# A change to a kernel

A Trainium2 kernel in Tile. Each change is traced through the code before it is run; then its result is given, and at the end why.

## The inputs

From the reference program:

~~~python
kernel_name = 'mk_xattn_ffn_d1_seqx_r4_7d5f06'
~~~

The reference program's inputs, by name, type and shape:

~~~text
x: float32 [32, 256, 256]
ctx_1024: float32 [32, 256, 256]
mask_BxS2_bf0: bool [32, 256]
L0_xattn_Wq: float32 [256, 1024]
L0_xattn_Wk: float32 [256, 1024]
L0_xattn_Wv: float32 [256, 1024]
L0_xattn_Wo: float32 [1024, 256]
L0_xattn_bo: float32 [256]
L0_ffn_router_w: float32 [32, 256]
L0_ffn_router_b: float32 [32]
L0_ffn_weights1: float32 [32, 256, 64]
L0_ffn_bias1: float32 [32, 64]
L0_ffn_weights2: float32 [32, 64, 256]
L0_ffn_bias2: float32 [32, 256]
~~~

## The kernel

This version passes the check below.

~~~python
from contextlib import ExitStack
import concourse.bass as bass
import concourse.tile as tile
from concourse import mybir
from concourse.masks import make_identity
from concourse._compat import with_exitstack
F32 = mybir.dt.float32
F32R = mybir.dt.float32r
BF16 = mybir.dt.bfloat16
I32 = mybir.dt.int32
U8 = mybir.dt.uint8
AF = mybir.ActivationFunctionType
ALU = mybir.AluOpType
AX = mybir.AxisListType
P = 128
NEG = -1.0e30
EPS = 1e-5
NONE = 1 << 20
PLAN = (26, 5)
@with_exitstack
def xattn_moe_kernel(ctx, tc, x, cxT, mask, wq, wk, wv, wo, bo, rwT_in, rb, w1, b1T_in, w2, b2, wtab, out, plan=None):
    nc = tc.nc
    B, N, D = x.shape
    INNER = wq.shape[1]
    DH = 64
    NPAIR = INNER // (2 * DH)
    NT = N // P
    ND = D // P
    SCALE = DH ** -0.5
    SW = P + N
    G = B * NPAIR
    E, _, H = w1.shape
    NE2 = E // 2
    SUB = 64
    NCOL = wtab.shape[2]
    plan = PLAN if plan is None else plan
    cp = ctx.enter_context(tc.tile_pool(name="const", bufs=1))
    one = ctx.enter_context(tc.tile_pool(name="one", bufs=1))
    two = ctx.enter_context(tc.tile_pool(name="two", bufs=2))
    three = ctx.enter_context(tc.tile_pool(name="three", bufs=3))
    small = ctx.enter_context(tc.tile_pool(name="small", bufs=3))
    ps_s = ctx.enter_context(tc.tile_pool(name="ps_s", bufs=1, space=bass.MemoryType.PSUM))
    ps_t = ctx.enter_context(tc.tile_pool(name="ps_t", bufs=2, space=bass.MemoryType.PSUM))
    ps_m = ctx.enter_context(tc.tile_pool(name="ps_m", bufs=4, space=bass.MemoryType.PSUM))
    def psm(name):
        return ps_m.tile([P, 512], F32, tag="mm", name=name)
    def pst(name):
        return ps_t.tile([P, 512], F32, tag="t", name=name)
    st = [dict() for _ in range(B)]
    todo = []
    crowded = []
    def f32(ap):
        return ap.bitcast(F32)
    def load_x(b):
        s = st[b]
        s["x"] = two.tile([P, NT, D], F32, tag="x", name=f"x_{b}", bufs=3)
        nc.sync.dma_start(out=s["x"], in_=x[b].rearrange("(t p) d -> p t d", p=P))
        s["m"] = two.tile([P, N], U8, tag="m", name=f"m_{b}", bufs=3)
        nc.sync.dma_start(out=s["m"], in_=mask[b : b + 1, :].to_broadcast([P, N]))
    def load_c(b):
        s = st[b]
        s["c"] = one.tile([P, ND, N], F32, tag="xn", name=f"c_{b}")
        nc.sync.dma_start(out=s["c"], in_=cxT[b].rearrange("(c p) n -> p c n", p=P))
    load_x(0)
    load_c(0)
    def halves(name, cols):
        return (
            cp.tile([P, cols[0], cols[1]], F32R, name=f"{name}_hi", tag=f"{name}_hi"),
            cp.tile([P, cols[0], cols[1]], F32R, name=f"{name}_lo", tag=f"{name}_lo"),
        )
    wqh, wql = halves("wq", (ND, INNER))
    wkh, wkl = halves("wk", (ND, INNER))
    wvh, wvl = halves("wv", (ND, INNER))
    woh, wol = halves("wo", (NPAIR, D))
    stage = []
    def load_piece(src, hi, lo):
        raw = two.tile([P, 512], F32, tag="xx", name="raw")
        nc.sync.dma_start(out=raw.rearrange("p (a b) -> p a b", a=src.shape[1]), in_=src)
        stage.append((raw.rearrange("p (a b) -> p a b", a=src.shape[1]), hi, lo))
    def split_piece():
        raw, hi, lo = stage.pop(0)
        nc.scalar.copy(hi, raw)
        nc.vector.tensor_tensor(lo, raw, f32(hi), ALU.subtract)
    def weight_in(w, hi, lo, f0, f1):
        src = w.rearrange("(c p) f -> p c f", p=P)
        for f in range(f0, f1, 256):
            load_piece(src[:, :, f : f + 256], hi[:, :, f : f + 256], lo[:, :, f : f + 256])
            split_piece()
    ident = cp.tile([P, P], F32, name="ident")
    make_identity(nc, ident)
    causal = cp.tile([P, SW], F32, name="causal")
    nc.gpsimd.memset(causal, 0.0)
    nc.gpsimd.affine_select(
        out=causal[:, :P], in_=causal[:, :P], compare_op=ALU.is_ge, fill=NEG,
        base=0, pattern=[[-1, P]], channel_multiplier=1,
    )
    nc.gpsimd.affine_select(
        out=causal[:, P:], in_=causal[:, P:], compare_op=ALU.is_ge, fill=NEG,
        base=P, pattern=[[-1, N]], channel_multiplier=1,
    )
    iota = cp.tile([P, P], F32, name="iota")
    nc.gpsimd.iota(iota, pattern=[[1, P]], base=0, channel_multiplier=0, allow_small_or_imprecise_dtypes=True)
    iotac2 = cp.tile([P, 2], F32, name="iotac")
    nc.gpsimd.iota(iotac2, pattern=[[0, 2]], base=0, channel_multiplier=1, allow_small_or_imprecise_dtypes=True)
    iotac = iotac2[:, :1]
    NKB = 2
    kls = []
    for k in range(NKB):
        t = cp.tile([P, 2, N], F32R, name=f"kl{k}")
        nc.gpsimd.memset(f32(t), 0.0)
        kls.append(t)
    pTs = []
    for k in range(2):
        t = cp.tile([P, 2, SW + 1], F32, name=f"pT{k}")
        nc.gpsimd.memset(t[:, :, SW : SW + 1], 1.0)
        pTs.append(t)
    bo_sb = cp.tile([P, D], F32, name="bo_sb")
    nc.scalar.dma_start(out=bo_sb, in_=bo.rearrange("(o d) -> o d", o=1).to_broadcast([P, D]))
    rwT = cp.tile([P, ND, E], F32, name="rwT")
    nc.scalar.dma_start(out=rwT, in_=rwT_in)
    rb_sb = cp.tile([E, 1], F32, name="rb_sb")
    nc.scalar.dma_start(out=rb_sb, in_=rb.rearrange("(e o) -> e o", o=1))
    iom = cp.tile([P, E], F32, name="iom")
    nc.gpsimd.iota(iom, pattern=[[1, E]], base=-1000, channel_multiplier=0, allow_small_or_imprecise_dtypes=True)
    before = cp.tile([P, P], BF16, name="before")
    nc.gpsimd.memset(before, 1.0)
    nc.gpsimd.affine_select(
        out=before, in_=before, compare_op=ALU.is_gt, fill=0.0,
        base=0, pattern=[[1, P]], channel_multiplier=-1,
    )
    ones_bf = cp.tile([P, P], BF16, name="ones_bf")
    nc.gpsimd.memset(ones_bf, 1.0)
    ids_all = cp.tile([P, B * NT], I32, name="ids_all")
    nc.gpsimd.iota(ids_all, pattern=[[P, B * NT]], base=0, channel_multiplier=1)
    class Group:
        pass
    groups = []
    row0 = 0
    dram = ctx.enter_context(tc.tile_pool(name="dram", bufs=1, space=bass.MemoryType.DRAM))
    none = two.tile([P, 512], I32, tag="xx", name="none")
    nc.gpsimd.memset(none, NONE)
    for k, nrow in enumerate(plan):
        q = Group()
        q.k, q.row0, q.nrow = k, row0, nrow
        q.tok = nrow * N
        q.nsub = q.tok // SUB + E - 1
        q.nsub += q.nsub % 2
        q.nu = q.nsub // 2
        q.nblk = E * q.tok // SUB
        nrows = -(-(q.nblk + q.nsub) * SUB // (P * 512)) * P * 512 // SUB
        q.ids = dram.tile([nrows, SUB], I32, name=f"ids{k}")
        flat = q.ids.rearrange("(a p r) c -> a p (r c)", p=P, r=512 // SUB)
        for a in range(flat.shape[0]):
            nc.gpsimd.dma_start(out=flat[a], in_=none)
        q.xs = dram.tile([q.tok, 2 * D], F32, name=f"xs{k}")
        q.base = cp.tile([P, E], F32, name=f"base{k}")
        nc.gpsimd.iota(q.base, pattern=[[q.tok, E]], base=0, channel_multiplier=0, allow_small_or_imprecise_dtypes=True)
        q.cnt = q.base
        groups.append(q)
        row0 += nrow
    NXG = 5
    xgs, hhs = [], []
    for k in range(NXG):
        t = cp.tile([P, 2 * D], F32, name=f"xg{k}")
        nc.gpsimd.memset(t, 0.0)
        xgs.append(t)
    for k in range(2):
        t = cp.tile([H + 1, 2, SUB], F32, name=f"hh{k}")
        nc.gpsimd.memset(t, 1.0)
        hhs.append(t)
    def group_of(b):
        for q in groups:
            if q.row0 <= b < q.row0 + q.nrow:
                return q
        return None
    def norms(todo):
        n = len(todo) * NT
        mv = small.tile([P, n, 2], F32, tag="mv", name="mv")
        for k, (b, src) in enumerate(todo):
            for t in range(NT):
                bs = small.tile([P, nc.vector.BN_STATS_DIM], F32, tag="bs", name="bs")
                nc.vector.bn_stats(bs, st[b][src][:, t, :])
                yield
                nc.vector.bn_aggr(mv[:, k * NT + t, :], bs)
                yield
        v = small.tile([P, n], F32, tag="nv", name="nv")
        nc.vector.tensor_scalar(v, mv[:, :, 1], EPS, None, ALU.add)
        yield
        y = small.tile([P, n], F32, tag="ny", name="ny")
        yi = small.tile([P, n], I32, tag="nyi", name="nyi")
        nc.vector.tensor_scalar(yi, v.bitcast(I32), 1, None, ALU.logical_shift_right)
        yield
        nc.vector.tensor_scalar(y.bitcast(I32), yi, -1, 0x5F3759DF, ALU.mult, ALU.add)
        h = small.tile([P, n], F32, tag="nh", name="nh")
        nc.vector.tensor_scalar(h, v, -0.5, None, ALU.mult)
        yield
        for _ in range(3):
            q = small.tile([P, n], F32, tag="nq", name="nq")
            nc.vector.tensor_tensor(q, y, y, ALU.mult)
            yield
            nc.vector.tensor_tensor(q, q, h, ALU.mult)
            yield
            y2 = small.tile([P, n], F32, tag="ny", name="ny2")
            nc.vector.scalar_tensor_tensor(y2, q, 1.5, y, op0=ALU.add, op1=ALU.mult)
            y = y2
            yield
        for k, (b, src) in enumerate(todo):
            st[b]["norm", src] = (mv[:, k * NT : (k + 1) * NT, :], y[:, k * NT : (k + 1) * NT])
    chains = {}
    def fill():
        for key in list(chains):
            try:
                next(chains[key])
                return
            except StopIteration:
                del chains[key]
    def finish_chain(key):
        for _ in chains.pop(key, ()):
            pass
    def normalise(b, src, dst):
        mv, rs = st[b].pop(("norm", src))
        for t in range(NT):
            nc.vector.tensor_scalar(
                dst[:, t, :], st[b][src][:, t, :], mv[:, t, 0:1], rs[:, t : t + 1], ALU.subtract, ALU.mult
            )
    def masks(b):
        s = st[b]
        s["madd"] = two.tile([P, SW], F32, tag="madd", name=f"madd_{b}")
        nc.vector.scalar_tensor_tensor(
            s["madd"][:, :P], s["m"][:, :P], NEG, causal[:, :P], op0=ALU.mult, op1=ALU.min
        )
        nc.vector.scalar_tensor_tensor(
            s["madd"][:, P:], s["m"], NEG, causal[:, P:], op0=ALU.mult, op1=ALU.min
        )
    def blinds(b):
        s = st[b]
        cand = one.tile([P, P], F32, tag="cand", name=f"cand_{b}")
        nc.vector.scalar_tensor_tensor(cand, s["m"][:, :P], 1000.0, iota, op0=ALU.mult, op1=ALU.add)
        yield
        first = two.tile([P, 1], F32, tag="first", name=f"first_{b}")
        nc.vector.tensor_reduce(first, cand, AX.X, ALU.min)
        yield
        s["blindT"] = two.tile([P, P], F32, tag="blindT", name=f"blindT_{b}")
        nc.vector.tensor_scalar(s["blindT"], iota, first, 1.0 / N, ALU.is_lt, ALU.mult)
        s["blind"] = two.tile([P, 2], F32, tag="blind", name=f"blind_{b}")
        nc.vector.tensor_scalar(s["blind"], iotac2, first, float(N - P), ALU.is_lt, ALU.mult)
    def split_ctx(b):
        s = st[b]
        s["ch"] = two.tile([P, ND, N], F32R, tag="ch", name=f"ch_{b}")
        s["cl"] = two.tile([P, ND, N], F32R, tag="cl", name=f"cl_{b}")
        nc.scalar.copy(s["ch"], s["c"])
        nc.gpsimd.tensor_tensor(s["cl"], s["c"], f32(s["ch"]), ALU.subtract)
    def transposes(src, name):
        pt = psm(name)
        for c in range(ND):
            for t in range(NT):
                nc.tensor.transpose(
                    pt[:, c * N + t * P : c * N + (t + 1) * P], src[:, t, c * P : (c + 1) * P], ident
                )
        return pt
    def normal_x(b):
        st[b]["xn"] = one.tile([P, NT, D], F32, tag="xn", name=f"xn_{b}")
        normalise(b, "x", st[b]["xn"])
    def split_x(b):
        s = st[b]
        pt = transposes(s["xn"], f"xt_{b}")
        s["xh"] = two.tile([P, ND, N], F32R, tag="xh", name=f"xh_{b}")
        s["xl"] = two.tile([P, ND, N], F32R, tag="xl", name=f"xl_{b}")
        p3 = pt.rearrange("p (c n) -> p c n", c=ND)
        def after():
            nc.scalar.copy(s["xh"], p3)
            nc.vector.tensor_tensor(s["xl"], p3, f32(s["xh"]), ALU.subtract)
            nc.gpsimd.tensor_tensor(
                s["x"], s["x"], bo_sb.rearrange("p (o d) -> p o d", o=1).to_broadcast([P, NT, D]), ALU.add
            )
        return after
    def mm3(dst, terms):
        n = len(terms)
        for k, (l, r) in enumerate(terms):
            nc.tensor.matmul(dst, lhsT=l, rhs=r, start=(k == 0), stop=(k == n - 1))
    def proj(g):
        b, i = divmod(g, NPAIR)
        s = st[b]
        js = slice(i * P, (i + 1) * P)
        pp = psm(f"pp_{g}")
        for o, wh, wl, h, l in ((0, wqh, wql, "xh", "xl"), (N, wkh, wkl, "ch", "cl")):
            terms = []
            for c in range(ND):
                terms += [
                    (wh[:, c, js], s[h][:, c, :]), (wl[:, c, js], s[h][:, c, :]), (wh[:, c, js], s[l][:, c, :]),
                ]
            mm3(pp[:, o : o + N], terms)
        def after():
            qh = two.tile([P, N], F32R, tag="qh", name=f"qh_{g}")
            qs = two.tile([P, 2, N], F32R, tag="qs", name=f"qs_{g}")
            ks = two.tile([P, 2, N], F32R, tag="ks", name=f"ks_{g}")
            kl = kls[g % NKB]
            low, high = slice(0, DH), slice(DH, P)
            own, other = (low, high), (high, low)
            if not (todo or crowded):
                nc.scalar.copy(qh, pp[:, :N])
                for h in range(2):
                    nc.sync.dma_start(out=f32(qs[own[h], h, :]), in_=f32(qh[own[h], :]))
                for h in range(2):
                    nc.scalar.copy(ks[own[h], h, :], pp[own[h], N:])
                    nc.sync.dma_start(out=f32(ks[other[h], h, :]), in_=f32(ks[own[h], h, :]))
                ql = two.tile([P, N], F32R, tag="ql", name=f"ql_{g}")
                nc.vector.tensor_tensor(ql, pp[:, :N], f32(qh), ALU.subtract)
                for h in range(2):
                    nc.sync.dma_start(out=f32(qs[other[h], h, :]), in_=f32(ql[own[h], :]))
            else:
                for h in range(2):
                    nc.scalar.copy(ks[own[h], h, :], pp[own[h], N:])
                    nc.sync.dma_start(out=f32(ks[other[h], h, :]), in_=f32(ks[own[h], h, :]))
                for h in range(2):
                    nc.scalar.copy(qs[own[h], h, :], pp[own[h], :N])
                nc.scalar.copy(qh[:, :P], pp[:, :P])
                for h in range(2):
                    nc.vector.tensor_tensor(qs[other[h], h, :], pp[own[h], :N], f32(qs[own[h], h, :]), ALU.subtract)
            for h in range(2):
                nc.vector.tensor_tensor(kl[own[h], h, :], pp[own[h], N:], f32(ks[own[h], h, :]), ALU.subtract)
                fill()
            st[b]["q", i] = (qh, qs, ks)
        return after
    def vproj(b, t, g):
        s = st[b]
        if t == 0:
            s["v", g] = one.tile([P, NT, 512], F32, tag=f"v{g}", name=f"v_{b}_{g}")
        pv = psm(f"pv_{b}_{t}_{g}")
        fs = slice(g * 512, (g + 1) * 512)
        ts = slice(t * P, (t + 1) * P)
        terms = []
        for c in range(ND):
            h, l = s["ch"][:, c, ts], s["cl"][:, c, ts]
            terms += [(h, wvh[:, c, fs]), (h, wvl[:, c, fs]), (l, wvh[:, c, fs])]
        mm3(pv, terms)
        return lambda: nc.scalar.copy(s["v", g][:, t, :], pv)
    def scores(g):
        b, i = divmod(g, NPAIR)
        qx, qs, ks = st[b].pop(("q", i))
        kl = kls[g % NKB]
        s1 = ps_s.tile([P, 512], F32, tag="s1", name=f"s1_{g}").rearrange("p (h n) -> p h n", h=2)
        s0 = ps_s.tile([P, 512], F32, tag="s0", name=f"s0_{g}")[:, : 2 * P].rearrange("p (h n) -> p h n", h=2)
        for h in range(2):
            mm3(s1[:, h, :], [(qs[:, h, P:], ks[:, h, :]), (qs[:, h, P:], kl[:, h, :])])
        nc.tensor.matmul(s0, lhsT=qx[:, :P], rhs=kl[:, :, :P], start=True, stop=False, skip_group_check=True)
        for h in range(2):
            nc.tensor.matmul(
                s0[:, h, :], lhsT=qs[:, h, :P], rhs=ks[:, h, :P], start=False, stop=True, skip_group_check=True
            )
        return s0, s1
    def softmax(g, ss):
        b, i = divmod(g, NPAIR)
        s = st[b]
        neg = two.tile([P, 2, SW], F32, tag="neg", name=f"neg_{g}", bufs=4)
        pr = neg
        nm = small.tile([P, NT, 2], F32, tag="nm", name=f"nm_{g}")
        sm = small.tile([P, NT, 2], F32, tag="sm", name=f"sm_{g}")
        rc = small.tile([P, NT, 2], F32, tag="rc", name=f"rc_{g}")
        seg = (slice(0, P), slice(P, SW))
        for t in (1, 0):
            for h in range(2):
                nc.vector.tensor_tensor_reduce(
                    out=neg[:, h, seg[t]], in0=ss[t][:, h, :], in1=s["madd"][:, seg[t]],
                    scale=-SCALE, scalar=3.0e38, op0=ALU.add, op1=ALU.min,
                    accum_out=nm[:, t, h : h + 1],
                )
                nc.scalar.activation(
                    pr[:, h, seg[t]], neg[:, h, seg[t]], AF.Exp, scale=-1.0,
                    bias=nm[:, t, h : h + 1], accum_out=sm[:, t, h : h + 1],
                )
        def after():
            normal_p(g, neg, sm, rc)
        return after, neg
    def normal_p(g, pr, sm, rc):
        s = st[g // NPAIR]
        seg = (slice(0, P), slice(P, SW))
        nc.vector.tensor_tensor(sm[:, 0, :], sm[:, 0, :], s["blind"], ALU.add)
        fill()
        nc.vector.reciprocal(rc, sm)
        fill()
        pn = pr
        for t in (1, 0):
            if todo or crowded:
                for h in range(2):
                    nc.vector.tensor_scalar(pn[:, h, seg[t]], pr[:, h, seg[t]], rc[:, t, h : h + 1], None, ALU.mult)
            else:
                w = seg[t].stop - seg[t].start
                nc.gpsimd.tensor_tensor(
                    pn[:, :, seg[t]], pr[:, :, seg[t]],
                    rc[:, t, :].rearrange("p (h o) -> p h o", o=1).to_broadcast([P, 2, w]), ALU.mult,
                )
    def prob_t(g, pr):
        pT = pTs[g % 2]
        pts = []
        for h in range(2):
            pt = pst(f"t_{g}_{h}")
            for k in range(3):
                nc.tensor.transpose(pt[:, k * P : (k + 1) * P], pr[:, h, k * P : (k + 1) * P], ident)
            pts.append(pt)
        def after():
            for h in range(2):
                nc.scalar.copy(pT[:, h, :SW], pts[h][:, :SW])
        return after
    later = []
    def attend(g):
        b, i = divmod(g, NPAIR)
        s = st[b]
        pT = pTs[g % 2]
        po = psm(f"po_{g}")
        for t in range(NT):
            for h in range(2):
                nc.tensor.matmul(
                    po[h * DH : (h + 1) * DH, t * P : (N if t == 0 else N + 1)],
                    lhsT=s["v", i // 4][:, t, (2 * i + h) % 8 * DH : ((2 * i + h) % 8 + 1) * DH],
                    rhs=pT[:, h, (0 if t == 0 else N) : (N if t == 0 else SW + 1)],
                    start=(t == 0),
                    stop=(t == NT - 1),
                    skip_group_check=True,
                )
        def after():
            o = two.tile([P, N + 1], F32, tag="o0", name=f"o0_{g}")
            nc.scalar.copy(o, po[:, : N + 1])
            oh = one.tile([P, N], F32R, tag=f"oh{i}", name=f"oh_{g}")
            ol = one.tile([P, N], F32R, tag=f"ol{i}", name=f"ol_{g}")
            def rest():
                nc.vector.scalar_tensor_tensor(
                    o[:, :P], s["blindT"], o[:, N : N + 1], o[:, :P], op0=ALU.mult, op1=ALU.add
                )
                fill()
                nc.vector.tensor_copy(oh, o[:, :N])
                fill()
                nc.gpsimd.tensor_tensor(ol, o[:, :N], f32(oh), ALU.subtract)
            later.append(rest)
            s["o", i] = (oh, ol)
        return after
    def output(b, u):
        s = st[b]
        t, k = u % 2, u // 2
        if u == 0:
            s["pa"] = psm(f"pa_{b}")
            s["xx"] = two.tile([P, NT, 2 * D], F32, tag="xx", name=f"xx_{b}")
            s["x1n"], s["x1"] = s["xx"][:, :, :D], s["xx"][:, :, D:]
        ts = slice(t * P, (t + 1) * P)
        terms = []
        for i in range(4 * k, 4 * k + 4):
            terms += [(s["o", i][0][:, ts], w[:, i, :]) for w in (woh, wol)]
        for i in range(4 * k, 4 * k + 4):
            terms.append((s["o", i][1][:, ts], woh[:, i, :]))
        pa = s["pa"][:, t * D : (t + 1) * D]
        for n, (l, r) in enumerate(terms):
            nc.tensor.matmul(
                pa, lhsT=l, rhs=r, start=(u == 0 and n == 0), stop=(u >= 2 and n == len(terms) - 1),
                skip_group_check=True,
            )
        if u == 3:
            return lambda: nc.vector.tensor_tensor(
                s["x1"], s["pa"].rearrange("p (t d) -> p t d", t=NT), s["x"], ALU.add
            )
    def x1_transposed(b):
        s = st[b]
        pt = transposes(s["x1n"], f"x1t_{b}")
        s["x1T"] = one.tile([P, ND, N], F32, tag="xn", name=f"x1T_{b}")
        return lambda: nc.scalar.copy(s["x1T"].rearrange("p c n -> p (c n)"), pt)
    def router(b):
        s = st[b]
        pl = psm(f"pl_{b}")
        for c in range(ND):
            nc.tensor.matmul(pl[:E, :N], lhsT=rwT[:, c, :], rhs=s["x1T"][:, c, :], start=(c == 0), stop=(c == ND - 1))
        s["lt"] = one.tile([E, N], F32, tag="lt", name=f"lt_{b}")
        return lambda: nc.scalar.activation(s["lt"], pl[:E, :N], AF.Identity, bias=rb_sb)
    def choice(b):
        s = st[b]
        lt = s["lt"]
        pt = psm(f"lg_{b}")
        for t in range(NT):
            nc.tensor.transpose(pt[:, t * E : (t + 1) * E], lt[:, t * P : (t + 1) * P], ident[:E, :E])
        lg = pt[:, : NT * E].rearrange("p (t e) -> p t e", t=NT)
        def chain():
            mx = small.tile([P, NT], F32, tag="mx", name=f"mx_{b}")
            nc.vector.tensor_reduce(mx, lg, AX.X, ALU.max)
            yield
            cd = small.tile([P, NT, E], F32, tag="cd", name=f"cd_{b}")
            for t in range(NT):
                nc.vector.scalar_tensor_tensor(
                    cd[:, t, :], lg[:, t, :], mx[:, t : t + 1], iom, op0=ALU.is_equal, op1=ALU.mult
                )
            yield
            mi = small.tile([P, NT], F32, tag="mi", name=f"mi_{b}")
            nc.vector.tensor_reduce(mi, cd, AX.X, ALU.min)
            s["mi"] = mi
            yield
            if group_of(b) is not None:
                s["oneh"] = oh = small.tile([P, NT, E], BF16, tag="oh", name=f"oneh_{b}", bufs=2)
                for t in range(NT):
                    nc.vector.tensor_scalar(oh[:, t, :], iom, mi[:, t : t + 1], None, ALU.is_equal)
        return lambda: chains.__setitem__(("choice", b), chain())
    def keep(b):
        q = group_of(b)
        nc.sync.dma_start(
            out=q.xs[(b - q.row0) * N : (b - q.row0 + 1) * N, :].rearrange("(t p) d -> p t d", p=P), in_=st[b]["xx"]
        )
    def places(b):
        s = st[b]
        q = group_of(b)
        oh = s["oneh"]
        pk = psm(f"pk_{b}")
        nc.tensor.matmul(pk[:, : NT * E], lhsT=before, rhs=oh.rearrange("p t e -> p (t e)"), start=True, stop=False, skip_group_check=True)
        nc.tensor.matmul(pk[:, E : 2 * E], lhsT=ones_bf, rhs=oh[:, 0, :], start=False, stop=True, skip_group_check=True)
        nc.tensor.matmul(pk[:, 2 * E : 3 * E], lhsT=ones_bf, rhs=oh[:, 0, :], start=True, stop=False, skip_group_check=True)
        nc.tensor.matmul(pk[:, 2 * E : 3 * E], lhsT=ones_bf, rhs=oh[:, 1, :], start=False, stop=True, skip_group_check=True)
        def chain():
            cnt = two.tile([P, E], F32, tag=f"cnt{q.k}", name=f"cnt_{b}")
            at = small.tile([P, NT, E], F32, tag="at", name=f"at_{b}", bufs=2)
            nc.vector.tensor_tensor(
                at, pk[:, : NT * E].rearrange("p (t e) -> p t e", t=NT),
                q.cnt.rearrange("p (o e) -> p o e", o=1).to_broadcast([P, NT, E]), ALU.add,
            )
            nc.vector.tensor_tensor(cnt, pk[:, 2 * E : 3 * E], q.cnt, ALU.add)
            q.cnt = cnt
            yield
            nc.vector.tensor_tensor(at, at, oh, ALU.mult)
            yield
            to = small.tile([P, NT], F32, tag="to", name=f"to_{b}", bufs=2)
            nc.vector.tensor_reduce(to, at, AX.X, ALU.add)
            yield
            s["to"] = two.tile([P, NT], I32, tag="toi", name=f"toi_{b}")
            nc.vector.tensor_copy(s["to"], to)
        return lambda: chains.__setitem__(("places", b), chain())
    def put_ids(b, t):
        q = group_of(b)
        nc.gpsimd.indirect_dma_start(
            out=q.ids.rearrange("r (c o) -> (r c) o", o=1),
            out_offset=bass.IndirectOffsetOnAxis(ap=st[b]["to"][:, t : t + 1], axis=0),
            in_=ids_all[:, b * NT + t : b * NT + t + 1], in_offset=None,
            bounds_check=q.nblk * SUB - 1, oob_is_err=False,
        )
    def lay_out(q):
        n = q.nsub
        k = q.k
        def tiny(shape, dt, name):
            return one.tile(shape, dt, tag=f"lay_{name}", name=f"{name}{k}")
        cf = tiny([P, E], F32, "cf")
        nc.vector.scalar_tensor_tensor(cf, q.cnt, float(SUB - 1), q.base, op0=ALU.add, op1=ALU.subtract)
        ci = tiny([P, E], I32, "ci")
        nc.vector.tensor_copy(ci, cf)
        cs = tiny([P, E], I32, "cs")
        nc.vector.tensor_scalar(cs, ci, SUB.bit_length() - 1, None, ALU.logical_shift_right)
        tl = tiny([P, E], F32, "tl")
        nc.vector.tensor_copy(tl, cs)
        cum = tl
        d = 1
        while d < E:
            nxt = tiny([P, E], F32, f"cum{d}")
            nc.vector.tensor_copy(nxt[:, :d], cum[:, :d])
            nc.vector.tensor_tensor(nxt[:, d:], cum[:, d:], cum[:, : E - d], ALU.add)
            cum = nxt
            d *= 2
        rows = tiny([P, 2], F32, "rows")
        exps = tiny([P, 2], F32, "exps")
        nh = -(-n // P)
        for h in range(nh):
            le = tiny([P, E], F32, f"le{h}")
            me = tiny([P, 1], F32, f"me{h}")
            nc.vector.tensor_scalar(me, iotac, float(h * P), None, ALU.add)
            nc.vector.tensor_scalar(le, cum, me, None, ALU.is_le)
            nc.vector.tensor_reduce(exps[:, h : h + 1], le, AX.X, ALU.add)
            nc.vector.tensor_tensor(le, le, tl, ALU.mult)
            done = tiny([P, 1], F32, f"done{h}")
            nc.vector.tensor_reduce(done, le, AX.X, ALU.add)
            nc.vector.tensor_tensor(me, me, done, ALU.subtract)
            nc.vector.scalar_tensor_tensor(
                rows[:, h : h + 1], exps[:, h : h + 1], float(q.tok // SUB), me, op0=ALU.mult, op1=ALU.add
            )
        rowi = tiny([P, 2], I32, "rowi")
        nc.vector.tensor_copy(rowi[:, :nh], rows[:, :nh])
        nc.vector.tensor_scalar(exps[:, :nh], exps[:, :nh], float(E - 1), None, ALU.min)
        pe = psm(f"pe_{k}")
        for h in range(nh):
            m = min(P, n - h * P)
            nc.tensor.matmul(
                pe[:1, h * P : h * P + m], lhsT=exps[:m, h : h + 1], rhs=ident[:m, :m], start=True, stop=True
            )
        q.exp = one.tile([1, n], I32, tag=f"exp{k}", name=f"exp{k}")
        nc.vector.tensor_copy(q.exp, pe[:1, :n])
        q.got = []
        for h in range(nh):
            m = min(P, n - h * P)
            g = one.tile([P, SUB], I32, tag=f"got{h}", name=f"got{k}_{h}")
            nc.gpsimd.indirect_dma_start(
                out=g[:m, :], out_offset=None, in_=q.ids,
                in_offset=bass.IndirectOffsetOnAxis(ap=rowi[:m, h : h + 1], axis=0),
                bounds_check=q.ids.shape[0] - 1, oob_is_err=False,
            )
            q.got.append((g, m))
    def indices(q):
        n, k = q.nsub, q.k
        pi = psm(f"pi_{k}")
        for h, (g, m) in enumerate(q.got):
            gf = one.tile([P, 2, SUB], F32, tag=f"gf{h}", name=f"gf{k}_{h}")
            for w in range(2):
                nc.vector.tensor_copy(gf[:m, w, :], g[:m, :])
            nc.tensor.transpose(pi[:, h * P : h * P + m], gf[:m].rearrange("p w c -> p (w c)"), ident[:m, :m])
        both = pi[:, :n].rearrange("p (u w) -> p w u", w=2)
        q.tok_out = one.tile([P, q.nu], I32, tag=f"tok_out{k}", name=f"tok_out{k}")
        q.tok_in = q.tok_out
        if q.row0:
            q.tok_in = one.tile([P, q.nu], I32, tag=f"tok_in{k}", name=f"tok_in{k}")
        for w in range(2):
            r = slice(w * SUB, (w + 1) * SUB)
            nc.vector.tensor_copy(q.tok_out[r], both[r, w, :])
            if q.row0:
                nc.vector.tensor_scalar(q.tok_in[r], both[r, w, :], float(-q.row0 * N), None, ALU.add)
    outf = out.rearrange("b n d -> (b n) d")
    fetched = {}
    seen = []
    last_w = []
    def fetch(q, u):
        xg = xgs[len(seen) % NXG]
        seen.append(u)
        nc.gpsimd.indirect_dma_start(
            out=xg, out_offset=None, in_=q.xs,
            in_offset=bass.IndirectOffsetOnAxis(ap=q.tok_in[:, u : u + 1], axis=0),
            bounds_check=q.tok - 1, oob_is_err=False,
        )
        wx = two.tile([P, 2, NCOL], F32, tag="wx", name=f"wx_{q.k}_{u}", bufs=NXG)
        for w in range(2):
            with ExitStack() as after:
                if last_w:
                    after.enter_context(tc.issue_after(last_w[-1].ins))
                e = nc.sync.value_load(q.exp[0:1, 2 * u + w : 2 * u + w + 1], min_val=0, max_val=E - 1)
                last_w.append(
                    nc.sync.dma_start(out=wx[:, w, :], in_=wtab[bass.ds(e, 1), :, :].rearrange("o p f -> (o p) f"))
                )
        fetched[q.k, u] = (xg, wx)
    def unit_in(q, u):
        xg, wx = fetched[q.k, u]
        pt = pst(f"ut_{q.k}_{u}")
        for c in range(ND):
            nc.tensor.transpose(pt[:, c * P : (c + 1) * P], xg[:, c * P : (c + 1) * P], ident)
        xt = two.tile([P, ND, P], F32, tag="xt", name=f"xt_{q.k}_{u}")
        return xt, lambda: nc.scalar.copy(xt.rearrange("p c n -> p (c n)"), pt[:, : ND * P])
    def unit_mid(q, u, xt, bank):
        xg, wx = fetched[q.k, u]
        ph = bank[:, D:]
        for c in range(ND):
            for w in range(2):
                nc.tensor.matmul(
                    ph[w * H : (w + 1) * H, :SUB],
                    lhsT=wx[:, w, c * H : (c + 1) * H],
                    rhs=xt[:, c, w * SUB : (w + 1) * SUB],
                    start=(c == 0),
                    stop=(c == ND - 1),
                    skip_group_check=True,
                )
        hh = hhs[u % 2]
        def after():
            for w in range(2):
                r = slice(w * H, (w + 1) * H)
                b1 = wx[r, w, NCOL - 1 : NCOL]
                if w == 0:
                    nc.scalar.activation(hh[:H, w, :], ph[r, :SUB], AF.Relu, bias=b1)
                else:
                    nc.vector.tensor_scalar(hh[:H, w, :], ph[r, :SUB], b1, 0.0, ALU.add, ALU.max)
        return hh, after
    def unit_out(q, u, hh, bank):
        xg, wx = fetched.pop((q.k, u))
        py = bank
        for w in range(2):
            nc.tensor.matmul(
                py[w * SUB : (w + 1) * SUB, :D],
                lhsT=hh[:, w, :],
                rhs=wx[: H + 1, w, 2 * H : 2 * H + D],
                start=True,
                stop=True,
                skip_group_check=True,
            )
        def after():
            yo = two.tile([P, D], F32, tag="yo", name=f"yo_{q.k}_{u}")
            nc.vector.scalar_tensor_tensor(yo, py[:, :D], 0.0, xg[:, D:], op0=ALU.max, op1=ALU.add)
            ins = nc.gpsimd.indirect_dma_start(
                out=outf, out_offset=bass.IndirectOffsetOnAxis(ap=q.tok_out[:, u : u + 1], axis=0),
                in_=yo, in_offset=None, bounds_check=B * N - 1, oob_is_err=False,
            )
            tc.declare_no_dep(ins.ins, group="out", reason="every token is written once")
            tc.add_to_no_dep_group("out", ins.ins)
        return after
    def dense_weights():
        w1s, w2s = [], []
        for c in range(ND):
            t = cp.tile([P, E, H], F32, name=f"w1_{c}", tag=("wq_hi", "wq_lo")[c])
            nc.sync.dma_start(out=t, in_=w1[:, c * P : (c + 1) * P, :].rearrange("e p h -> p e h"))
            w1s.append(t)
        for c in range(2):
            t = cp.tile([P, NE2 // 2, D], F32, name=f"w2_{c}", tag=("wk_hi", "wk_lo")[c])
            nc.sync.dma_start(
                out=t, in_=w2.rearrange("(r e) h d -> (e h) r d", e=2)[:, c * NE2 // 2 : (c + 1) * NE2 // 2, :]
            )
            w2s.append(t)
        sel = one.tile([E, E, H], BF16, tag="v0", name="sel")
        nc.vector.tensor_scalar(
            sel, ident[:E, :E].rearrange("p (e o) -> p e o", o=1).to_broadcast([E, E, H]), NEG, None, ALU.mult
        )
        b2_sb = one.tile([E, D], F32, tag="v1", name="b2_sb")
        nc.sync.dma_start(out=b2_sb, in_=b2)
        return w1s, w2s, sel, b2_sb
    b1T = cp.tile([P, NE2], F32, name="b1T")
    nc.scalar.dma_start(out=b1T, in_=b1T_in)
    dw = []
    def onehots(b):
        s = st[b]
        finish_chain(("choice", b))
        oh = one.tile([P, NT, E], F32, tag="dh", name=f"dh_{b}")
        ph = psm(f"dph_{b}")
        for t in range(NT):
            nc.vector.tensor_scalar(oh[:, t, :], iom, s["mi"][:, t : t + 1], None, ALU.is_equal)
            nc.tensor.transpose(ph[:E, t * P : (t + 1) * P], oh[:, t, :], ident)
        s["ohT"] = one.tile([E, N], F32, tag="lt", name=f"ohT_{b}")
        nc.scalar.copy(s["ohT"], ph[:E, :N])
        s["notT"] = one.tile([E, N], BF16, tag="notT", name=f"notT_{b}")
        nc.vector.tensor_scalar(s["notT"], ph[:E, :N], -1.0, 1.0, ALU.mult, ALU.add)
        s["h"] = [
            cp.tile([P, NE2 // 2, N], F32, tag=("wv_hi", "wv_lo")[c], name=f"h{c}_{b}") for c in range(2)
        ]
    def hidden(b, r):
        s = st[b]
        ph = psm(f"phid_{b}_{r}")
        nc.tensor.matmul(
            ph[:, :N],
            lhsT=dw[0][2][:, 2 * r : 2 * r + 2, :].rearrange("p e h -> p (e h)"),
            rhs=s["notT"],
            start=True,
            stop=False,
        )
        for c in range(ND):
            nc.tensor.matmul(
                ph[:, :N],
                lhsT=dw[0][0][c][:, 2 * r : 2 * r + 2, :].rearrange("p e h -> p (e h)"),
                rhs=s["x1T"][:, c, :],
                start=False,
                stop=(c == ND - 1),
            )
        dst = s["h"][r // (NE2 // 2)][:, r % (NE2 // 2), :]
        def after():
            if r % 2 == 0:
                nc.scalar.activation(dst, ph[:, :N], AF.Relu, bias=b1T[:, r : r + 1])
            else:
                nc.vector.tensor_scalar(dst, ph[:, :N], b1T[:, r : r + 1], 0.0, ALU.add, ALU.max)
        return after
    def second(b, t):
        s = st[b]
        py = psm(f"py_{b}_{t}")
        ts = slice(t * P, (t + 1) * P)
        nc.tensor.matmul(py[:, :D], lhsT=s["ohT"][:, ts], rhs=dw[0][3], start=True, stop=False)
        for r in range(NE2):
            c, k = divmod(r, NE2 // 2)
            nc.tensor.matmul(
                py[:, :D], lhsT=s["h"][c][:, k, ts], rhs=dw[0][1][c][:, k, :], start=False, stop=(r == NE2 - 1)
            )
            if r % 3 == 2:
                experts()()
        y = two.tile([P, D], F32, tag="yo", name=f"y_{b}_{t}")
        nc.vector.scalar_tensor_tensor(y, py[:, :D], 0.0, s["x1"][:, t, :], op0=ALU.max, op1=ALU.add)
        ins = nc.sync.dma_start(out=out[b, ts, :], in_=y)
        tc.declare_no_dep(ins.ins, group="out", reason="every token is written once")
        tc.add_to_no_dep_group("out", ins.ins)
    AHEAD = 2
    def prefetch():
        for q, u in todo[:AHEAD]:
            if (q.k, u) not in fetched:
                fetch(q, u)
    flow = [None, None]
    steps = [0]
    def experts(bank=None):
        prefetch()
        old, mid = flow
        after = []
        if old is not None or mid is not None:
            steps[0] += 1
            name = f"u_{steps[0]}"
            bank = psm(name) if bank is None else ps_s.tile([P, 512], F32, tag=bank, name=name)
        if old is not None:
            after.append(unit_out(*old, bank))
        if mid is not None:
            hh, f = unit_mid(*mid, bank)
            mid = (*mid[:2], hh)
            after.append(f)
        new = None
        if todo:
            q, u = todo.pop(0)
            xt, f = unit_in(q, u)
            new = (q, u, xt)
            after.append(f)
        flow[:] = [mid, new]
        def finish():
            for f in reversed(after):
                f()
            prefetch()
        return finish
    ends = {q.row0 + q.nrow - 1: q for q in groups}
    def work(r, k):
        routed = group_of(r) is not None
        if k == -12:
            load_x(r)
        elif k == -10:
            load_c(r)
        elif k == -8:
            split_ctx(r)
        elif k == -7:
            masks(r)
        elif k == -6:
            chains["blinds", r] = blinds(r)
        elif k == -5:
            normal_x(r)
        elif k == -2:
            finish_chain(("blinds", r))
        elif k == 12:
            chains["norms", r] = norms([(r, "x1")] + [(r + 3, "x")] * (r + 3 < B))
        elif k == 16:
            finish_chain(("norms", r))
            normalise(r, "x1", st[r]["x1n"])
        elif k == 17 and routed:
            keep(r)
        elif k in (22, 23) and routed:
            finish_chain(("places", r))
            put_ids(r, k - 22)
            if k == 23 and r in ends:
                crowded.append(r)
        elif k == 24 and r in ends:
            lay_out(ends[r])
        elif k == 26 and r in ends:
            q = ends[r]
            indices(q)
            todo.extend((q, u) for u in range(q.nu))
    def products(r, k):
        if k == -4:
            return split_x(r)
        if k in (-2, -1):
            return vproj(r, k + 2, 0)
        if k in (4, 5):
            return vproj(r, k - 4, 1)
        if 8 <= k < 12:
            return output(r, k - 8)
        if k == 17:
            return x1_transposed(r)
        if k == 18:
            return router(r)
        if k == 19:
            return choice(r)
        if k == 21:
            finish_chain(("choice", r))
            if group_of(r) is not None:
                return places(r)
    weight_in(wq, wqh, wql, 0, 256)
    weight_in(wk, wkh, wkl, 0, 256)
    masks(0)
    for _ in blinds(0):
        pass
    for _ in norms([(0, "x")]):
        pass
    split_ctx(0)
    normal_x(0)
    split_x(0)()
    weight_in(wv, wvh, wvl, 0, 512)
    proj(0)()
    proj(1)()
    for b in range(1, min(B, 3)):
        load_x(b)
    vproj(0, 0, 0)()
    vproj(0, 1, 0)()
    if B > 1:
        for _ in norms([(b, "x") for b in range(1, min(B, 3))]):
            pass
        load_c(1)
    rest = [
        lambda f=f: (weight_in(wq, wqh, wql, f, f + 256), weight_in(wk, wkh, wkl, f, f + 256))
        for f in (256, 512, 768)
    ]
    rest.append(lambda: weight_in(wv, wvh, wvl, 512, 1024))
    def wo_in():
        for k in range(0, NPAIR, 2):
            load_piece(
                wo.rearrange("(j p) d -> p j d", p=P)[:, k : k + 2, :], woh[:, k : k + 2, :], wol[:, k : k + 2, :]
            )
            split_piece()
    rest.append(wo_in)
    LAG = 2
    probs = {}
    late = []
    def slot(g):
        b, i = divmod(g, NPAIR)
        rows = [(r, g - r * NPAIR) for r in range(min(B - 1, b + 2), max(-1, b - 4), -1)]
        steps = -(-len(todo) // max(1, G - g)) if g < G else 2 * (row0 == B or g < G + 4)
        after_t = None
        if g - LAG in probs:
            after_t = prob_t(g - LAG, probs.pop(g - LAG))
        while late:
            late.pop(0)()
        if after_t is not None:
            after_t()
        after_s = None
        if g < G:
            after_s, probs[g] = softmax(g, scores(g))
        while later:
            later.pop(0)()
        if rest:
            rest.pop(0)()
        after_p = proj(g + 2) if g + 2 < G else None
        after_e = experts("s0") if steps > 0 else None
        for r, k in rows:
            work(r, k)
        for _ in range(3):
            fill()
        if after_e is not None:
            after_e()
        if after_s is not None:
            after_s()
        if after_p is not None:
            after_p()
        after_f = [f for f in (products(r, k) for r, k in rows) if f is not None]
        if g == G and row0 < B:
            dw.append(dense_weights())
        after_e = experts() if steps > 1 else None
        for f in after_f:
            f()
        if after_e is not None:
            after_e()
        if 0 <= g - LAG < G:
            late.append(attend(g - LAG))
        if steps > 2:
            experts()()
    engines = {mybir.EngineType.PE, mybir.EngineType.Activation, mybir.EngineType.DVE}
    with tc.manual_schedule(engines=engines):
        for g in range(G + (19 if row0 == B else 13)):
            slot(g)
        for b in range(row0, B):
            onehots(b)
            for r in range(NE2):
                after = hidden(b, r)
                experts()()
                after()
            for t in range(NT):
                second(b, t)
        while todo or any(flow):
            experts()()
def layout(inputs):
    import numpy as np
    a = {k: np.asarray(v) for k, v in inputs.items()}
    rw = a["L0_ffn_router_w"]
    w1, b1, w2, b2 = (a[f"L0_ffn_{k}"] for k in ("weights1", "bias1", "weights2", "bias2"))
    E, D, H = w1.shape
    tab = np.zeros((E, P, 2 * H + D + 1), w1.dtype)
    for c in range(D // P):
        tab[:, :, c * H : (c + 1) * H] = w1[:, c * P : (c + 1) * P, :]
    tab[:, :H, 2 * H : 2 * H + D] = w2
    tab[:, H, 2 * H : 2 * H + D] = b2
    tab[:, :H, -1] = b1
    tab[:, H:, -1] = b1
    out = {
        "x": a["x"], "ctxT": a["ctx_1024"].transpose(0, 2, 1), "mask": a["mask_BxS2_bf0"],
        "wq": a["L0_xattn_Wq"], "wk": a["L0_xattn_Wk"], "wv": a["L0_xattn_Wv"], "wo": a["L0_xattn_Wo"],
        "bo": a["L0_xattn_bo"], "rwT": rw.reshape(E, D // P, P).transpose(2, 1, 0), "rb": a["L0_ffn_router_b"],
        "w1": w1, "b1T": b1.reshape(E // 2, 2 * H).T, "w2": w2, "b2": b2, "wtab": tab,
    }
    return {k: np.ascontiguousarray(v) for k, v in out.items()}
def kernel(**inputs):
    import numpy as np
    import concourse.bacc as bacc
    from concourse.bass_utils import run_bass_kernel_spmd
    arrays = layout(inputs)
    nc = bacc.Bacc("TRN2", target_bir_lowering=False, num_devices=1)
    args = [
        nc.dram_tensor(f"in_{n}_dram", a.shape, mybir.dt.from_np(a.dtype), kind="ExternalInput").ap()
        for n, a in arrays.items()
    ]
    shape = tuple(inputs["x"].shape)
    args.append(nc.dram_tensor("out_0_dram", shape, F32, kind="ExternalOutput").ap())
    with tile.TileContext(nc) as tc:
        xattn_moe_kernel(tc, *args)
    r = run_bass_kernel_spmd(nc, [{f"in_{n}_dram": a for n, a in arrays.items()}], core_ids=[0])
    return r.results[0]["out_0_dram"]
~~~

## The check

Each version is built for the chip and then run in the instruction-level simulator with its race detector on. The run must end, and the outputs must be finite and agree with the reference within bounds. A version can fail by a data race, a semaphore race, a deadlock, NaN or inf, wrong values, a read of memory that it has not written, or a refusal by the build. The simulator fills memory that was never written with NaN and refuses most reads of bytes that still belong to an earlier tile. Tile gives a tile its slot at its first write; tiles of one tag take their slots in the order in which the code first writes them, while other ready work may be reordered; a deadlock over slots is found when the kernel is built. The race detector takes semaphore waits and drains, with what follows from them, as order. Queue order serves between TensorE's matmuls and transposes, except in the row-tile case below; on another engine it does not order a compute instruction's write after an earlier compute instruction's read, whatever the distance. It also counts as data races, when nothing orders them, two engines on one PSUM bank and 32-partition quadrant, reads included; two matmuls from different row tiles of one tiling mode into one bank and quadrant; and two Pool instructions in which different Q7 cores both read or both write the same 16 partitions, the cores being counted from each operand's start partition. A wait on an engine's compute instruction covers its earlier compute instructions. Most reads of SBUF or PSUM bytes last written under another tensor's name are refused, padding included.

## Change 1, to the kernel above

~~~diff
--- before.py
+++ after.py
@@ -798,8 +798,17 @@
             prefetch()
         return finish
     ends = {q.row0 + q.nrow - 1: q for q in groups}
+    STEPS = ("wo", "norms", "x1n", "x1T", "router", "choice", "places", "ids", "lay", "idx")
+    usual = dict(zip(STEPS, ((8, 9, 10, 11), 12, 16, 17, 18, 19, 21, (22, 23), 24, 26)))
+    quick = dict(zip(STEPS, ((8, 9, 10, 10), 12, 14, 15, 16, 17, 18, (19, 19), 20, 21)))
+    hasty = dict(zip(STEPS, ((8, 9, 10, 10), 11, 12, 12, 13, 14, 15, (16, 16), 17, 18)))
+    def steps_of(r):
+        if r >= min(row0, B) - 1:
+            return hasty
+        return quick if r in ends else usual
     def work(r, k):
         routed = group_of(r) is not None
+        at = steps_of(r)
         if k == -12:
             load_x(r)
         elif k == -10:
@@ -814,43 +823,49 @@
             normal_x(r)
         elif k == -2:
             finish_chain(("blinds", r))
-        elif k == 12:
+        if k == at["norms"]:
             chains["norms", r] = norms([(r, "x1")] + [(r + 3, "x")] * (r + 3 < B))
-        elif k == 16:
+        if k == at["x1n"]:
             finish_chain(("norms", r))
             normalise(r, "x1", st[r]["x1n"])
-        elif k == 17 and routed:
-            keep(r)
-        elif k in (22, 23) and routed:
-            finish_chain(("places", r))
-            put_ids(r, k - 22)
-            if k == 23 and r in ends:
+            if routed:
+                keep(r)
+        if not routed:
+            return
+        for t in range(NT):
+            if k == at["ids"][t]:
+                finish_chain(("places", r))
+                put_ids(r, t)
+        if r in ends:
+            q = ends[r]
+            if k == at["places"]:
                 crowded.append(r)
-        elif k == 24 and r in ends:
-            lay_out(ends[r])
-        elif k == 26 and r in ends:
-            q = ends[r]
-            indices(q)
-            todo.extend((q, u) for u in range(q.nu))
+            if k == at["lay"]:
+                lay_out(q)
+            if k == at["idx"]:
+                indices(q)
+                todo.extend((q, u) for u in range(q.nu))
     def products(r, k):
+        at = steps_of(r)
         if k == -4:
-            return split_x(r)
+            yield split_x(r)
         if k in (-2, -1):
-            return vproj(r, k + 2, 0)
+            yield vproj(r, k + 2, 0)
         if k in (4, 5):
-            return vproj(r, k - 4, 1)
-        if 8 <= k < 12:
-            return output(r, k - 8)
-        if k == 17:
-            return x1_transposed(r)
-        if k == 18:
-            return router(r)
-        if k == 19:
-            return choice(r)
-        if k == 21:
+            yield vproj(r, k - 4, 1)
+        for u in range(4):
+            if k == at["wo"][u]:
+                yield output(r, u)
+        if k == at["x1T"]:
+            yield x1_transposed(r)
+        if k == at["router"]:
+            yield router(r)
+        if k == at["choice"]:
+            yield choice(r)
+        if k == at["places"]:
             finish_chain(("choice", r))
             if group_of(r) is not None:
-                return places(r)
+                yield places(r)
     weight_in(wq, wqh, wql, 0, 256)
     weight_in(wk, wkh, wkl, 0, 256)
     masks(0)
@@ -917,7 +932,7 @@
             after_s()
         if after_p is not None:
             after_p()
-        after_f = [f for f in (products(r, k) for r, k in rows) if f is not None]
+        after_f = [f for r, k in rows for f in products(r, k) if f is not None]
         if g == G and row0 < B:
             dw.append(dense_weights())
         after_e = experts() if steps > 1 else None
~~~

### Trace

1. Hunks in diff order.
   - Three timetables (`usual`, `quick`, `hasty`) and `steps_of(r)` are added. No buffer is touched.
   - `work`: norms, x1n, keep, ids, crowded, lay_out and indices move to table offsets. They touch tags mv/ny, xx, toi, lay_*, got*, and DRAM `xs` and `ids`.
   - `products` becomes a generator. It touches PSUM tag `mm` and tags `xn`, `lt`, mx/cd/mi, oh, at, to.
   - `after_f` flattens the generators.

2. Shapes. `DH = 64` and NPAIR is 8, since `vproj` covers two groups of 512 columns and `fs` reaches 1024. `pt[:, c * N + ...]` fills one 512-column bank with ND=2, N=256, NT=2. PLAN (26, 5) gives `row0` = 31, and the dense tail for `range(row0, B)` points to B = 32, so G = 256. `ends` holds 25 and 30. `steps_of` gives hasty for r >= 30, quick for r = 25 and usual for every other row.

3. Does the usual table reproduce the old offsets? Wo is at 8..11, norms 12, x1n 16, x1T 17, router 18, choice 19, places 21, ids 22/23, lay 24, idx 26. The one move is `keep(r)`, from k=17 to k=16, directly after `normalise`. It reads `st[b]["xx"]`, whose halves are x1n, just written, and x1, written after k=11. Both writes precede the read in code, so the dependency is tracked. This closes.

4. Does the generator lose or reorder work? The comprehension drains each generator, and each `yield output(r, u)` runs the matmuls before the value passes on. For u=0,1,2 `output` returns None, which is filtered; u=3 returns the lambda. Two outputs at k=10 keep the order 2, 3. This closes.

5. Are all `("o", i)` ready for both halves at k=10? Pair 7 of row r has `attend` issued in slot 8r+9 and appended to `late`. Slot 8r+10 runs `late.pop(0)()`, then `later.pop(0)()`, which writes oh and ol, and only afterwards `products`. The x1 addition then comes in slot 8r+10, ahead of norms at 8r+11 (hasty) or 8r+12 (quick). This closes.

6. Counts and ids. Row 24 places is at g=192+21=213, row 25 at 200+18=218. Row 24 ids are at 214 and 215, row 25 both at 219, lay_out at 220, indices at 221. Row 29 places is at 232+21=253, row 30 at 240+15=255. Row 29 ids are at 254/255, row 30 at 256, lay_out at 257. The `q.cnt` chain stays in row order because `finish_chain(("places", r))` runs before later use. This closes.

7. Tag `xn` in pool `one` has bufs=1 and three users: `c_b` (`load_c`, k=-10), `xn_b` (`normal_x`, k=-5) and `x1T_b`. In the old timetable, modulo 8:
   - c is written in phase 6 and last read by `split_ctx` in phase 0 (k=-8).
   - x1T is written in phase 1 (k=17) and read by router in phase 2 (k=18).
   - xn is written in phase 3 and read by the transposes in phase 4.

   These lifetimes do not overlap. A first trip agrees: row 0 x1T is at g=17 and router at g=18, while row 3 has c at 14, split at 16 and xn at 19.

8. Does quick preserve that for row 25? Base 200: x1T at k=15 is g=215, router at k=16 is g=216. Row 28, base 224, has `load_c(28)` at g=214 and `split_ctx(28)` at g=216. Slot 215 has b=26, so its rows run from 28 to 23 and both are live. Code order is therefore:
   - g=214: `nc.sync.dma_start(out=s["c"], ...)` takes the single slot for c_28.
   - g=215: `nc.scalar.copy(s["x1T"].rearrange(...), pt)` is the first write of x1T_25, same tag.
   - g=216: `nc.scalar.copy(s["ch"], s["c"])` and the Pool subtraction read c_28.

9. Could the ACT copies change places? The loop stands in `tc.manual_schedule(engines=engines)` with Activation listed, so ACT keeps code order. The x1T copy needs the slot of c_28, whose release follows all its accessors. One accessor is the ACT copy into `ch`, which sits behind the x1T copy on the same engine. The Trainium skill describes ScalarE's queue as strict FIFO, so nothing overtakes there either.

10. Could x1T_25 get the slot before c_28? First writes of one tag follow code order, and `load_c(28)` is in slot 214, ahead of slot 215. The preceding holder, xn_27, is written at g=211 and read by the transposes at g=212, so c_28 does obtain the slot. No second slot exists: `one.tile(..., tag="xn")` passes no `bufs` override. The cycle is x1T copy → release of c_28 → ch copy → x1T copy.

11. Does hasty meet the same trouble? Row 30 x1T is at g=252 and router at 253; row 33 does not exist, so no c load intervenes. Row 29 has x1T at 249 and router at 250. Row 31 has x1T at 260 and router at 261, and later `hidden` reads it without another `xn` writer. Hasty is clear on this tag.

12. PSUM tag `mm`: `pa` is held from k=8 to k=10 instead of 11 on quick and hasty rows, a shorter hold. Nothing there comes before the cycle.

13. Weighing: the row 25 / row 28 collision on the one `xn` slot is certain on every schedule, because tag order and ACT order are both fixed. The rest of the retiming closes. The forecast is a deadlock over slots, found while the kernel is built, near slot 215.

Verdict before the run: it deadlocks (chance of passing: 4 in 100).

### Result

The version deadlocked.

~~~text
DeadlockException: Deadlock detected!
Tile w1_0_29075 (needed by I-29076, InstDMACopy from kernel.py::692) is waiting for a slot of tag 'wq_hi' of pool 'const' (bufs=1); all of that tag's slots are held by wq_hi_85.
Tile w1_1_29077 (needed by I-29078, InstDMACopy from kernel.py::692) is waiting for a slot of tag 'wq_lo' of pool 'const' (bufs=1); all of that tag's slots are held by wq_lo_86.
Tile w2_0_29079 (needed by I-29080, InstDMACopy from kernel.py::696) is waiting for a slot of tag 'wk_hi' of pool 'const' (bufs=1); all of that tag's slots are held by wk_hi_87.
Tile w2_1_29081 (needed by I-29082, InstDMACopy from kernel.py::696) is waiting for a slot of tag 'wk_lo' of pool 'const' (bufs=1); all of that tag's slots are held by wk_lo_88.
Tile x_29_22546 (needed by I-22547, InstDMACopy from kernel.py::57) is waiting for a slot of tag 'x' of pool 'two' (bufs=3); all of that tag's slots are held by x_26_20088, x_27_20899, x_28_21710.
Tile m_31_25460 (needed by I-25461, InstDMACopy from kernel.py::59) is waiting for a slot of tag 'm' of pool 'two' (bufs=3); all of that tag's slots are held by m_28_21712, m_29_22548, m_30_23961.
Tile x1T_25_22076 (needed by I-22078, InstTensorCopy from kernel.py::464) is waiting for a slot of tag 'xn' of pool 'one' (bufs=1); all of that tag's slots are held by c_28_21934.
If the tiles on a line above must be live at the same time, raise bufs= for their tag or give some of them another tag.
  line 993, in kernel: with tile.TileContext(nc) as tc:
~~~

## Trying a fix

Steps 8 to 10 found it: `x1T_25` waits for tag `xn`, held by `c_28`; the other lines are waiters behind it. `quick` set x1T at 15, slot 215, between `load_c(28)` at 214 and `split_ctx(28)` at 216. Offset 16 puts the write after that release.

~~~diff
--- before.py
+++ after.py
@@ -801,5 +801,5 @@
     STEPS = ("wo", "norms", "x1n", "x1T", "router", "choice", "places", "ids", "lay", "idx")
     usual = dict(zip(STEPS, ((8, 9, 10, 11), 12, 16, 17, 18, 19, 21, (22, 23), 24, 26)))
-    quick = dict(zip(STEPS, ((8, 9, 10, 10), 12, 14, 15, 16, 17, 18, (19, 19), 20, 21)))
+    quick = dict(zip(STEPS, ((8, 9, 10, 10), 12, 14, 16, 17, 18, 19, (20, 20), 21, 22)))
     hasty = dict(zip(STEPS, ((8, 9, 10, 10), 11, 12, 12, 13, 14, 15, (16, 16), 17, 18)))
     def steps_of(r):
~~~

In slot 216 `split_ctx(28)` stands in `work`, before the x1T copy, which comes after `products`. The router reads `x1T_25` in slot 217, and `xn_28` is first written in 219, so the three lifetimes on `xn` separate. Later steps each move by one slot; `lt` and `q.cnt` keep their order. The risk left is a second fault in the four `mm` banks, or in the `hasty` rows, that the first deadlock hid. Chance of passing: 85 in 100.

The patched version passed the check.

The run confirms that offset 16 ends the slot cycle, and no fault in the `mm` banks or the `hasty` rows showed; the patched version was not run on a chip. The patch cures the fault. It gives up one slot of the advance: row 25's steps from x1T on come one slot later than in change 1, with `indices` at k=22, still before the usual 26. A tag of its own for x1T would also part the lifetimes, but its 2,048 bytes a partition do not fit in SBUF beside what the pools already take; it was not run.

## Why change 1 failed

The rule comes from the slot rules under "The check" and from the code. A single-slot tag is given in the order of first writes, and `manual_schedule` keeps Activation in code order. A tile that needs the slot must therefore not be first written on that engine ahead of the holder's last read there.

In the passing kernel the same copy ran at k=17, slot 217, with its router read at 218. That lay after the reads of c_28 at 216 and before the first write of xn_28 at 219.

On a chip. The build stops while the instructions are being ordered, so no program exists and nothing reaches a chip.

The trace in hindsight. The forecast was right, by the real cause. Steps 8 to 10 decided it, and they hold. Step 2 infers B = 32 from the tail; the message's m_31 shows at least 32 rows, and the row 25 cycle does not depend on B, since `min(row0, B) - 1` is 30 either way. Step 11's absent row 33 does rest on that inference. The result settles step 10: c_28 did hold the single slot. The deadlock left the counts and ids of step 6 untested; the patched version passes with their order kept, row 25 places at 219 and ids at 220.

To carry over. When one row's step is moved in a software-pipelined schedule, list every user of each single-slot tag across the neighbouring rows by absolute slot number. Check that no new first write falls between another tile's first write and its last use where that use stands behind the new write on an engine kept in code order, or depends on work that does.
